# Half-step mixture-of-experts layers on both sides of a state-space layer

A Trainium2 kernel in raw Bass, and a series of changes to it. Each change is traced through the code, then its result is given.

The kernel routes tokens to experts by their top logit, gives each expert a fixed number of slots, and gathers, transforms and scatters the slot rows by indirect DMA. Between the two routed layers a batch loop computes a state-space layer with lag tables, a scan on the vector engine and matmuls on the tensor engine. Each engine has its own instruction stream: sync and gpsimd move data, scalar evacuates and normalises, vector counts, scans and rates, and tensor does the matrix products. The eight PSUM banks are reused many times under fixed numbers, for example bank 1 for group sums and bank 2 for rank sums and states. Order between the engines comes from explicit semaphores, and many of their wait values are computed from the batch, expert, slot tile or routing piece.

## The inputs

The reference program's inputs, by name, type and shape:

~~~text
L0_attn_u: float32 [8, 512, 128]
L0_attn_a_params: float32 [64]
L0_attn_B_w: float32 [128, 128]
L0_attn_C_w: float32 [128, 128]
L0_attn_D: float32 [128]
L0_ffn_gate_w: float32 [128, 8]
L0_ffn_w1: float32 [8, 128, 512]
L0_ffn_w2: float32 [8, 512, 128]
~~~

## The kernel

This version passes the check below. Parts that the changes do not touch are left out, as marked.

~~~python
import concourse.bass as bass
from concourse import mybir
from contextlib import ExitStack
def macaron_moe_ssm_kernel(nc, x_in, x_turned, a_params, b_w, c_w_turned, d_skip, gate_w, w1, w2,
                           const_center, const_early, const_late, out):
    F32, F16, BF16, I16, I32, U32 = (mybir.dt.float32, mybir.dt.float16, mybir.dt.bfloat16, mybir.dt.int16,
                                     mybir.dt.int32, mybir.dt.uint32)
    ALU, ACT, AX = mybir.AluOpType, mybir.ActivationFunctionType, mybir.AxisListType.X
    NB, SEQ, D = x_in.shape
    E, _, F = w1.shape
    P = 128
    T = NB * SEQ
    TB = SEQ // P
    NT = T // P
    CAP = 160
    SLOTS = E * CAP
    NS = SLOTS // P
    FC = F // P
    HC = FC // 2
    Q = 32
    SW = 64
    NSTRIP = SLOTS // SW
    PIECES = [[(0, NB)], [(0, 4), (4, NB - 1), (NB - 1, NB)]]
    TURNED = [(0, 4), (4, NB - 1)]
    HALF = NT // 2
    ROUTE_FROM = PIECES[1][0][1]
    PITCH = D + E
    OWN = PITCH + E
    SKIP = 2.0 * T
    EPS = 1e-5
    ctx = ExitStack()
    with ctx:
        def sb(name, shape, dt=F32):
            return ctx.enter_context(nc.sbuf_tensor(name, shape, dt))
        def sem(name):
            return ctx.enter_context(nc.semaphore(name))
        banks = ctx.enter_context(nc.psum_tensor("bank", [P, 8, 512], F32))
# ... lines 38 to 42 left out
        def part(n):
            at[0] += n
            return ce[:, at[0] - n:at[0]]
# ... lines 46 to 144 left out
        x1_dram = nc.dram_tensor("x1_scratch", [T, D], F32, kind="Internal").ap()
        x_rows = x_in.rearrange("b s d -> (b s) d")
        out_rows = out.rearrange("b s d -> (b s) d")
        def tiles(rows, b):
            return rows[b * SEQ:(b + 1) * SEQ, :].rearrange("(p c) d -> p c d", c=TB)
# ... lines 150 to 152 left out
        d_w1 = [sem(f"d_w1_{i}") for i in range(2)]
        d_w2 = [sem(f"d_w2_{i}") for i in range(2)]
        d_xt = [sem(f"d_xt{b}") for b in range(NB)]
        d_x1 = [sem(f"d_x1_{b}") for b in range(NB)]
# ... lines 157 to 162 left out
        gate_ps, gate_sb, omega_ps, tables = sem("gate_ps"), sem("gate_sb"), sem("omega_ps"), sem("tables")
        logits, rank_set, skip_set, rows_set, fin_ps, fin_sb = (sem(n) for n in (
            "logits", "rank_set", "skip_set", "rows_set", "fin_ps", "fin_sb"))
        lgT_ps, lgT_sb = sem("lgT_ps"), sem("lgT_sb")
        def piece(n, k):
            return n * len(PIECES[0]) + k
        def y_out(b):
            at_ = 3 + 2 * (b % 2)
            return banks[:, at_:at_ + 2, 0:2 * OWN].rearrange("p h (c k) -> p h c k", c=2)
        def by_half(a):
            return a.rearrange("p (h c) k -> p h c k", h=2)
        def rank_in(n, wd):
            return (bank[2][:, 0:wd * E], bank[2][:, P:P + wd * E])[n].rearrange("p (e t) -> p e t", e=E)
        def hot_parts(n, k):
            t0, t1 = (b * TB for b in PIECES[n][k])
            return [(t0, (t0 + t1) // 2), ((t0 + t1) // 2, t1)] if n == 0 else [(t0, t1)]
        def parts_before(n, k):
            return sum(len(hot_parts(m, j)) for m in range(2) for j in range(len(PIECES[m])) if (m, j) < (n, k))
        marked, ranked, rank_read, hot, placed, indexed = (sem(n) for n in ("marked", "ranked", "rank_read", "hot",
                                                                            "placed", "indexed"))
        w1c_ps, w1c_sb = sem("w1c_ps"), sem("w1c_sb")
        rated, slotT_ps, slotT_sb, slot_logits = (sem(n) for n in ("rated", "slotT_ps", "slotT_sb", "slot_logits"))
        gsd_r, lg_r, pe_r = (sem(n) for n in ("gsd_r", "lg_r", "pe_r"))
        h_ps, h_sb, eo_ps, eo_sb, row_ps, row_sb = (sem(n) for n in ("h_ps", "h_sb", "eo_ps", "eo_sb", "row_ps",
                                                                     "row_sb"))
        svar, ssd_r, srs_r, u_r = (sem(n) for n in ("svar", "ssd_r", "srs_r", "u_r"))
        uT_ps, uT_sb, b_ps, va_r, vb_r, j_ps, z_r = (sem(n) for n in ("uT_ps", "uT_sb", "b_ps", "va_r", "vb_r", "j_ps",
                                                                      "z_r"))
        zc_r, zs_r, s_ps, s_sb, y_ps, lg2_r, x2_r = (sem(n) for n in ("zc_r", "zs_r", "s_ps", "s_sb", "y_ps", "lg2_r",
                                                                      "x2_r"))
        def experts_before(j):
            return -(-(j + 1) * P // CAP)
        def tiles_before(e):
            return -(-(e + 1) * CAP // P)
        def steps(text):
            return [(word[0], int(word[1])) for word in text.split()]
        pe_steps = steps("i0 x1 i1 x2 u0 i2 d0 i3 u1 i4 l0 l1 u2 i5 d1 i6 i7 l2 l3 l4 l5 i8 i9 l6 l7 l8 l9 "
                         "u3 d2 o0 o1 u4 o2 d3 o3 u5 o4 d4 u6 o5 d5 u7 d6 o6 d7 o7 o8 o9")
# ... lines 201 to 205 left out
        def _(sp):
# ... lines 207 to 212 left out
            for i in range(2):
                h = slice(i * E // 2, (i + 1) * E // 2)
                sp.dma_start(w1s[:, h, :], w1[h].rearrange("e d f -> d e f")).then_inc(d_w1[i], 16)
                for e in range(i * E // 2, (i + 1) * E // 2):
                    sp.dma_start(w2s[:, e, :, :], w2[e].rearrange("(c p) d -> p c d", p=P)).then_inc(d_w2[i], 16)
            sp.dma_start(dcol[:, :], d_skip.rearrange("(n o) -> n o", o=1)).then_inc(d_dcol, 16)
            sp.dma_start(x1_dram, x_rows).then_inc(d_fill, 16)
# ... lines 220 to 229 left out
        def _(pool):
            links = [0]
            def link(ins):
                links[0] += 1
                ins.then_inc(pool_chain, 1)
                pool.wait_ge(pool_chain, links[0])
# ... lines 236 to 246 left out
            def gather(n):
                pool.wait_ge(indexed, n + 1)
                pool.wait_ge(pool_set, 3)
                if n == 1:
                    pool.wait_ge(d_out, 16 * NB)
                    pool.wait_ge(row_sb, NS)
                for j in range(NS):
                    pool.indirect_dma_start(xg[:, j, :], None, (x_rows, out_rows)[n],
                                            bass.IndirectOffsetOnAxis(ap=tok[:, j:j + 1], axis=0),
                                            bounds_check=T - 1, oob_is_err=False).then_inc(d_gather[j], 16)
            def scatter(n):
                if n == 0:
                    pool.wait_ge(d_fill, 16)
                for j in range(NS):
                    pool.wait_ge(row_sb, n * NS + j + 1)
                    pool.indirect_dma_start((x1_dram, out_rows)[n],
                                            bass.IndirectOffsetOnAxis(ap=tok[:, j:j + 1], axis=0),
                                            xnew[:, j, :], None,
                                            bounds_check=T - 1, oob_is_err=False).then_inc(d_scatter, 16)
            gather(0)
            scatter(0)
# ... lines 268 to 270 left out
        def _(act):
            act.dma_start(gate[:, :], gate_w).then_inc(d_gate, 16)
            act.dma_start(ce[:, :], const_early).then_inc(d_early, 16)
            act.dma_start(par[:, :], a_params.rearrange("(n o) -> n o", o=1)).then_inc(d_par, 16)
            act.wait_ge(eps_set, 1)
            nc.scalar.activation(table_load[:, 0:1], eps[:, 0:1], ACT.Sqrt)
            act.wait_ge(d_early, 16)
            nc.scalar.copy(place_no[:, :, :], iota_place.unsqueeze(2).broadcast_to([P, SW, NT])).then_inc(place_set, 1)
            for k, (b0, b1) in enumerate(TURNED):
                rows = (b1 - b0) * Q
                act.wait_ge(lgT_ps, k + 1)
                nc.scalar.copy(lgT[0:rows, k, :], bank[2 + k][0:rows, :]).then_inc(lgT_sb, 1)
            act.wait_ge(set_ps, 1)
            nc.scalar.copy(g1[:, 0:D], bank[4][:, 0:P])
            nc.scalar.copy(g2[:, 0:D], bank[4][:, P:2 * P])
            nc.scalar.copy(bwT[:, :], bank[6][:, 0:P]).then_inc(tables, 1)
            act.wait_ge(set_ps, 2)
            nc.scalar.copy(gT[:, :], bank[4][:, 0:2 * P])
            nc.scalar.copy(bwc[:, :], bank[6][:, P:2 * P]).then_inc(tables, 1)
            act.wait_ge(set_ps, 3)
            nc.scalar.copy(g1[:, D:PITCH], bank[4][:, 0:E])
            nc.scalar.copy(g2[:, D:PITCH], bank[4][:, E:2 * E])
            nc.scalar.copy(bk[:, 0, :], bank[6][:, 0:D])
            nc.scalar.copy(bq[:, :], bank[6][:, D:2 * D]).then_inc(tables, 1)
            for e in range(E):
                act.wait_ge(w1c_ps, e + 1)
                nc.scalar.copy(w1s[:, e, :], bank[e % 2][:, :]).then_inc(w1c_sb, 1)
            def slots(n):
                def slot_in(j):
                    act.wait_ge(slotT_ps, n * NS + j + 1)
                    nc.scalar.copy(xcT[:, j * P:(j + 1) * P],
                                   bank[j % 2][:, 0:P]).then_inc(slotT_sb, 1)
                def relu(e):
                    for half in range(2):
                        act.wait_ge(h_ps, n * 2 * E + 2 * e + half + 1)
                        if e >= 2:
                            act.wait_ge(eo_ps, n * E + e - 1)
                        nc.scalar.activation(hT[:, e % 2, half * HC:(half + 1) * HC, :],
                                             bank[4 + half][:, 0:HC * CAP]
                                             .rearrange("p (c s) -> p c s", c=HC), ACT.Relu).then_inc(h_sb, 1)
                for kind, i in act_steps:
                    if kind == "i":
                        slot_in(i)
                    elif kind == "g":
                        act.wait_ge(rated, n * NS + NS)
                        nc.scalar.activation(gsd[:, :], gmv[:, :, 1], ACT.Sqrt, bias=eps[:, 0:1]).then_inc(gsd_r, 1)
                        nc.scalar.activation(table_load[:, 1:2], eps[:, 0:1], ACT.Exp)
                    elif kind == "e":
                        act.wait_ge(lg_r, n + 1)
                        nc.scalar.activation(pe_[:, :, :], lg[:, :, :], ACT.Exp).then_inc(pe_r, 1)
                    else:
                        relu(i)
            slots(0)
            act.wait_ge(fin_ps, 1)
            nc.scalar.copy(bkT[:, :, :], bank[0].rearrange("p (k n) -> p k n", k=TB))
            nc.scalar.copy(kall[:, 0:2 * PITCH], bank[1][:, 0:2 * PITCH])
            nc.scalar.copy(kall[:, 2 * PITCH:4 * PITCH], bank[6][:, 0:2 * PITCH])
            nc.scalar.copy(own[:, 0:PITCH], bank[1][:, 0:PITCH])
            nc.scalar.copy(own[:, PITCH:OWN], gate_c[:, 0:E]).then_inc(fin_sb, 1)
            def deviation(b):
                act.wait_ge(svar, b + 1)
                nc.scalar.activation(ssd[:, b, :], smv[:, b, :, 1], ACT.Sqrt, bias=eps[:, 0:1]).then_inc(ssd_r, 1)
            def normalise(b):
                act.wait_ge(srs_r, b + 1)
                if b >= 2:
                    act.wait_ge(uT_ps, b - 1)
                for c in range(TB):
                    ins = nc.scalar.activation(u[:, b % 2, c, :], x1[:, b * TB + c, :], ACT.Identity,
                                               scale=srs[:, b, c:c + 1])
                ins.then_inc(u_r, 1)
            def copy_uT(b):
                act.wait_ge(uT_ps, b + 1)
                if b >= 2:
                    act.wait_ge(y_ps, b - 1)
                nc.scalar.copy(uT[:, b % 2, :], bank[0]).then_inc(uT_sb, 1)
            def copy_s(b):
                act.wait_ge(s_ps, b + 1)
                if b >= 2:
                    act.wait_ge(y_ps, b - 1)
                nc.scalar.copy(s_in[:, b % 2, :], bank[2][:, 0:P]).then_inc(s_sb, 1)
            deviation(0)
            normalise(0)
            copy_uT(0)
            deviation(1)
            normalise(1)
            deviation(2)
            for i in range(NB):
                if i + 2 < NB:
                    normalise(i + 2)
                if i + 1 < NB:
                    copy_uT(i + 1)
                copy_s(i)
# ... lines 363 to 366 left out
        def _(dve):
            links = [0]
            def link(ins):
                links[0] += 1
                ins.then_inc(dve_chain, 1)
                dve.wait_ge(dve_chain, links[0])
            V = nc.vector
# ... lines 374 to 379 left out
            V.tensor_scalar(above_bf[:, :], tri_less_one, -1.0, None, ALU.mult)
            V.scalar_tensor_tensor(under_bf[:, :], tri_less_one, 1.0, ident, ALU.add, ALU.subtract).then_inc(rank_set, 1)
            def eigenvalues():
                dve.wait_ge(omega_ps, 1)
                link(V.tensor_copy(om[:, 0:1], bank[5][:, E:E + 1]))
                link(V.tensor_tensor(om[:, 1:2], om[:, 0:1], om[:, 0:1], ALU.mult))
                link(V.tensor_scalar(om[:, 2:3], om[:, 1:2], 1.0, None, ALU.add))
                link(V.reciprocal(om[:, 3:4], om[:, 2:3]))
                link(V.tensor_scalar(om[:, 2:3], om[:, 1:2], -1.0, 1.0, ALU.mult, ALU.add))
                V.memset(ct[:, 0:1], 1.0)
                V.memset(st[:, 0:1], 0.0)
                V.tensor_tensor(ct[:, 1:2], om[:, 2:3], om[:, 3:4], ALU.mult)
                link(V.scalar_tensor_tensor(st[:, 1:2], om[:, 0:1], -2.0, om[:, 3:4], ALU.mult, ALU.mult))
            def double(c, s, first, last):
                for level in range(first, last):
                    m = 1 << level
                    V.tensor_scalar(tmp[:, 0, 0:m], s[:, 1:m + 1], s[:, m:m + 1], None, ALU.mult)
                    link(V.tensor_scalar(tmp[:, 1, 0:m], c[:, 1:m + 1], s[:, m:m + 1], None, ALU.mult))
                    V.scalar_tensor_tensor(c[:, m + 1:2 * m + 1], c[:, 1:m + 1], c[:, m:m + 1], tmp[:, 0, 0:m],
                                           ALU.mult, ALU.subtract)
                    link(V.scalar_tensor_tensor(s[:, m + 1:2 * m + 1], s[:, 1:m + 1], c[:, m:m + 1],
                                                tmp[:, 1, 0:m], ALU.mult, ALU.add))
            def group_tables():
                V.memset(c4[:, 0:1], 1.0)
                V.memset(s4[:, 0:1], 0.0)
                V.tensor_copy(c4[:, 1:2], ct[:, TB:TB + 1])
                link(V.tensor_copy(s4[:, 1:2], st[:, TB:TB + 1]))
                double(c4, s4, 0, 7)
                V.tensor_scalar(s4n[:, :], s4[:, 0:P], -1.0, None, ALU.mult)
                V.memset(z[:, 0:1], 0.0)
            def turned_tables():
                dve.wait_ge(d_dcol, 16)
                V.tensor_scalar(skip[:, 0:D], ident, dcol[:, 0:1], None, ALU.mult)
                V.tensor_scalar(skip[:, D:PITCH], gate_c[:, 0:E], dcol[:, 0:1], None, ALU.mult).then_inc(skip_set, 1)
                dve.wait_ge(tables, 3)
                for k in range(1, TB):
                    link(V.tensor_scalar(turned[:, 0:D], bq[:, :], st[:, k:k + 1], None, ALU.mult))
                    link(V.scalar_tensor_tensor(bk[:, k, :], bk[:, 0, :], ct[:, k:k + 1], turned[:, 0:D],
                                                ALU.mult, ALU.subtract))
                    link(V.tensor_scalar(turned[:, :], g2[:, :], st[:, k:k + 1], None, ALU.mult))
                    ins = V.scalar_tensor_tensor(gall[:, TB - 1 - k, :], g1, ct[:, k:k + 1], turned[:, :],
                                                 ALU.mult, ALU.subtract)
                    if k + 1 < TB:
                        link(ins)
                ins.then_inc(rows_set, 1)
            def rate(logits_in, t0, wd):
                ts = slice(t0, t0 + wd)
                def by_batch(a):
                    return a.rearrange("p (b c) e -> p b c e", c=TB)
                link(V.reduce_max(top[:, ts].rearrange("p (b c) -> p b c", c=TB), logits_in, axis=AX))
                return V.tensor_tensor(by_batch(is_top[:, ts, :]), logits_in,
                                       by_batch(top[:, ts].unsqueeze(2).broadcast_to([P, wd, E])), ALU.is_equal)
            def choose(n, k, t0, wd):
                first = PIECES[n][k][0] * TB
                ts = slice(t0, t0 + wd)
                link(V.tensor_tensor(key[:, ts, :], is_top[:, ts, :],
                                     rev_bf[:, :].unsqueeze(1).broadcast_to([P, wd, E]), ALU.mult))
                link(V.reduce_max(top_key[:, ts], key[:, ts, :], axis=AX))
                return V.tensor_tensor(chosen[n][k][:, :, t0 - first:t0 - first + wd].rearrange("p e t -> p t e"),
                                       key[:, ts, :], top_key[:, ts].unsqueeze(2).broadcast_to([P, wd, E]), ALU.is_equal)
            def plain(a, wd):
                return a[:, 0:wd * E].rearrange("p (b c e) -> p b c e", c=TB, e=E)
            def mark(n, k, parts=(True, True)):
                b0, b1 = PIECES[n][k]
                if n == 0:
                    for g, (g0, g1_) in enumerate(TURNED):
                        dve.wait_ge(logits, g + 1)
                        nb = g1_ - g0
                        turned = bank[2 + g][:, 0:TB * nb * Q].rearrange("p (c b q) -> p b c q", b=nb, q=Q)
                        ins = rate(turned[:, :, :, 0:E], g0 * TB, nb * TB)
# ... lines 450 to 466 left out
            def count_up(n, k):
                V.tensor_tensor_scan(counted[n][k][:, :, :].rearrange("p e t -> p (e t)"),
                                     restart[n][k][:, :, :].rearrange("p e t -> p (e t)"),
                                     chosen[n][k][:, :, :].rearrange("p e t -> p (e t)"), 0.0,
                                     ALU.mult, ALU.add).then_inc(marked, 1)
            def read_rank(n, k):
                b0, b1 = PIECES[n][k]
                dve.wait_ge(ranked, piece(n, k) + 1)
                V.tensor_tensor(own_count[:, :, b0 * TB:b1 * TB], rank_in(n, (b1 - b0) * TB), chosen[n][k][:, :, :],
                                ALU.mult).then_inc(rank_read, 1)
            def make_hot(n, k, parts=(True, True)):
                b0, b1 = PIECES[n][k]
                wd = (b1 - b0) * TB
# ... lines 480 to 517 left out
            def slots(n):
                def slot_in(j):
                    dve.wait_ge(d_gather[j], 16 * (n + 1))
                    link(V.bn_stats(gstat[:, j, :], xg[:, j, :]))
                    V.bn_aggr(gmv[:, j, :], gstat[:, j, :]).then_inc(rated, 1)
                def half_prob():
                    dve.wait_ge(gsd_r, n + 1)
                    link(V.reciprocal(grs[:, :], gsd[:, :]))
                    dve.wait_ge(slot_logits, n + 1)
                    link(V.tensor_tensor(lg[:, :, :], bank[2][:, 0:NS * E].rearrange("p (t e) -> p t e", e=E),
                                         grs[:, :].unsqueeze(2).broadcast_to([P, NS, E]), ALU.mult))
                    link(V.reduce_max(lgx[:, :], lg[:, :, :], axis=AX))
                    V.tensor_tensor(lg[:, :, :], lg[:, :, :], lgx[:, :].unsqueeze(2).broadcast_to([P, NS, E]),
                                    ALU.subtract).then_inc(lg_r, 1)
                def half_prob_end():
                    dve.wait_ge(pe_r, n + 1)
                    link(V.reduce_sum(psm[:, :], pe_[:, :, :], axis=AX))
                    link(V.reciprocal(prc[:, :], psm[:, :]))
                    link(V.scalar_tensor_tensor(gscale[:, :], grs[:, :], 0.5, prc[:, :], ALU.mult, ALU.mult))
                for kind, i in dve_steps:
                    if kind == "i":
                        slot_in(i)
                    elif kind == "l":
                        half_prob()
                    elif kind == "d":
                        dve.wait_ge(eo_ps, n * E + i + 1)
                        V.tensor_copy(eoT[:, i * CAP:(i + 1) * CAP], bank[6 + i % 2][:, 0:CAP]).then_inc(eo_sb, 1)
                    elif kind == "f":
                        half_prob_end()
                    else:
                        dve.wait_ge(row_ps, n * NS + i + 1)
                        V.scalar_tensor_tensor(xnew[:, i, :], bank[2 + i % 2][:, 0:P],
                                               gscale[:, i:i + 1], xg[:, i, :], ALU.mult, ALU.add).then_inc(row_sb, 1)
            eigenvalues()
            dve.wait_ge(pool_set, 1)
            for k in range(len(PIECES[0])):
                mark(0, k)
                double(ct, st, 1, 2)
                read_rank(0, k)
                make_hot(0, k)
            index(0)
            group_tables()
            turned_tables()
            slots(0)
            def stats(b):
                dve.wait_ge(d_x1[b], 16)
                for c in range(TB):
                    ins = V.bn_stats(sstat[:, b, c, :], x1[:, b * TB + c, :])
                link(ins)
                for c in range(TB):
                    ins = V.bn_aggr(smv[:, b, c, :], sstat[:, b, c, :])
                ins.then_inc(svar, 1)
            def invert(b):
                dve.wait_ge(ssd_r, b + 1)
                V.reciprocal(srs[:, b, :], ssd[:, b, :]).then_inc(srs_r, 1)
            def turn_back(b):
                dve.wait_ge(b_ps, b + 1)
                if b >= 1:
                    dve.wait_ge(j_ps, b)
                V.tensor_tensor(vb[:, :], bank[1][:, 0:P], s4[:, 0:P], ALU.mult).then_inc(vb_r, 1)
                V.tensor_tensor(va[:, :], bank[1][:, 0:P], c4[:, 0:P], ALU.mult).then_inc(va_r, 1)
            def run(b):
                dve.wait_ge(va_r, b + 1)
                dve.wait_ge(j_ps, b + 1)
                V.tensor_tensor_scan(z[:, 1:P + 1], va[:, :], bank[1][:, P:2 * P], 0.0, ALU.add, ALU.add).then_inc(z_r, 1)
                dve.wait_ge(z_r, b + 1)
                if b >= 2:
                    dve.wait_ge(s_ps, b - 1)
                V.tensor_tensor(zs[:, b % 2, :], z[:, 0:P], s4n[:, :], ALU.mult).then_inc(zs_r, 1)
                V.tensor_tensor(zc[:, b % 2, :], z[:, 0:P], c4[:, 0:P], ALU.mult).then_inc(zc_r, 1)
            def rate_rows(b):
                dve.wait_ge(y_ps, b + 1)
                link(V.tensor_tensor(by_half(lg_own[:, :, :]), y_out(b)[:, :, :, PITCH:OWN],
                                     by_half(ssd[:, b, :].unsqueeze(2).broadcast_to([P, TB, E])), ALU.mult))
                V.tensor_tensor(by_half(logits2[:, b * TB:(b + 1) * TB, :]), y_out(b)[:, :, :, D:PITCH],
                                by_half(lg_own[:, :, :]), ALU.add).then_inc(lg2_r, 1)
            def add_back(b):
                V.tensor_tensor(by_half(x2[:, b * TB:(b + 1) * TB, :]), y_out(b)[:, :, :, 0:D],
                                by_half(x1[:, b * TB:(b + 1) * TB, :]), ALU.add).then_inc(x2_r, 1)
# ... lines 597 to 632 left out
        def _(pe):
            M = nc.tensor.matmul
            def keep_warm(n, to=4):
                for _ in range(n):
                    M(bank[to][:, :], ones_bf[:, :], warm_in[:, :], start=True, stop=True)
# ... lines 638 to 640 left out
            pe.wait_ge(d_gate, 16)
            M(bank[5][:, 0:E], center[:, :], gate[:, :], start=True, stop=True).then_inc(gate_ps, 1)
            keep_warm(2)
            pe.wait_ge(gate_sb, 1)
            def omega():
                pe.wait_ge(d_early, 16)
                pe.wait_ge(d_par, 16)
                M(bank[5][:, E:E + 1], sines[0:P // 2, :], par[:, :], start=True, stop=True).then_inc(omega_ps, 1)
            def gate_turned(k):
                for j, b in enumerate(range(*TURNED[k])):
                    pe.wait_ge(d_xt[b], 16)
                    ins = M(bank[2 + k][j * Q:(j + 1) * Q, :], gate_c[:, :], xt[:, b * SEQ:(b + 1) * SEQ],
                            start=True, stop=True)
                    if b + 1 < TURNED[k][1]:
                        keep_warm(2)
                ins.then_inc(lgT_ps, 1)
            def turn_logits(k):
                rows = (TURNED[k][1] - TURNED[k][0]) * Q
                pe.wait_ge(lgT_sb, k + 1)
                for c in range(TB):
                    ins = nc.tensor.transpose(bank[2 + k][:, c * rows:(c + 1) * rows],
                                              lgT[0:rows, k, c * P:(c + 1) * P], ident[0:rows, 0:rows])
                ins.then_inc(logits, 1)
            def gate_last():
                pe.wait_ge(d_xt[NB - 1], 16)
                for c in range(TB):
                    t = (NB - 1) * TB + c
                    ins = M(bank[1][:, c * E:(c + 1) * E], xt[:, t * P:(t + 1) * P], gate_c[:, 0:E],
                            start=True, stop=True)
                ins.then_inc(logits, 1)
            def center_w1(e0, e1):
                for e in range(e0, e1):
                    if e % (E // 2) == 0:
                        pe.wait_ge(d_w1[e // (E // 2)], 16)
                    if e >= 2:
                        pe.wait_ge(w1c_sb, e - 1)
                    M(bank[e % 2][:, :], center[:, :], w1s[:, e, :], start=True, stop=True).then_inc(w1c_ps, 1)
            def rank(n, k):
                b0, b1 = PIECES[n][k]
                nb = b1 - b0
                pe.wait_ge(marked, piece(n, k) + 1)
                pe.wait_ge(rank_set, 1)
                if n == 1 and k >= 1:
                    pe.wait_ge(rank_read, piece(1, k - 1) + 1)
                q = rank_in(n, nb * TB)
                for before in range(k):
                    last = (PIECES[n][before][1] - PIECES[n][before][0]) * TB - 1
                    M(q, ones_bf[:, :], counted[n][before][:, :, last:last + 1].broadcast_to([P, E, nb * TB]),
                      start=(before == 0), stop=False)
                M(q, ident_bf[:, :], counted[n][k][:, :, :], start=(k == 0), stop=False)
                ends = counted[n][k][:, :, TB - 1::TB].unsqueeze(3).broadcast_to([P, E, nb, TB])
                by_batch = q.rearrange("p e (b c) -> p e b c", c=TB)
                if nb > 1:
                    M(by_batch[:, :, 1:nb, :], above_bf[:, :], ends[:, :, 0:nb - 1, :], start=False, stop=False)
                ins = M(by_batch, under_bf[:, :], ends, start=False, stop=True)
                ins.then_inc(ranked, 1)
            def place(n, k):
                for part_no, (t0, t1) in enumerate(hot_parts(n, k)):
                    pe.wait_ge(hot, parts_before(n, k) + part_no + 1)
                    for t in range(t0, t1):
                        ins = M(bank[7][0:SW, 0:NSTRIP], hot_place[:, :, t], hot_tok[:, :, t],
                                start=(t == 0), stop=(t == NT - 1))
                if k == len(PIECES[n]) - 1:
                    ins.then_inc(placed, 1)
            def slots(n):
                for kind, i in pe_steps:
                    if kind == "x":
                        keep_warm(i)
                    elif kind == "i":
                        pe.wait_ge(d_gather[i], 16 * (n + 1))
                        if i >= 2:
                            pe.wait_ge(slotT_sb, n * NS + i - 1)
                        elif n == 0:
                            pe.wait_ge(w1c_sb, E)
                        nc.tensor.transpose(bank[i % 2][:, 0:P], xg[:, i, :], ident)\
                            .then_inc(slotT_ps, 1)
                    elif kind == "l":
                        pe.wait_ge(slotT_sb, n * NS + i + 1)
                        pe.wait_ge(indexed, n + 1)
                        ins = M(bank[2][:, i * E:(i + 1) * E], xcT[:, i * P:(i + 1) * P], gate_c[:, 0:E],
                                start=True, stop=True)
                        if i == NS - 1:
                            ins.then_inc(slot_logits, 1)
                    elif kind == "u":
                        pe.wait_ge(slotT_sb, n * NS + tiles_before(i))
                        for half in range(2):
                            if i >= 1:
                                pe.wait_ge(h_sb, n * 2 * E + 2 * (i - 1) + half + 1)
                            for c in range(HC):
                                ch = half * HC + c
                                ins = M(bank[4 + half][:, c * CAP:(c + 1) * CAP],
                                        w1s[:, i, ch * P:(ch + 1) * P], xcT[:, i * CAP:(i + 1) * CAP],
                                        start=True, stop=True)
                            ins.then_inc(h_ps, 1)
                    elif kind == "d":
                        if n == 0 and i % (E // 2) == 0:
                            pe.wait_ge(d_w2[i // (E // 2)], 16 * (E // 2))
                        pe.wait_ge(h_sb, n * 2 * E + 2 * i + 2)
                        if i >= 2:
                            pe.wait_ge(eo_sb, n * E + i - 1)
                        for c in range(FC):
                            ins = M(bank[6 + i % 2][:, 0:CAP], w2s[:, i, c, :], hT[:, i % 2, c, :],
                                    start=(c == 0), stop=(c == FC - 1))
                        ins.then_inc(eo_ps, 1)
                    else:
                        pe.wait_ge(eo_sb, n * E + min(E, experts_before(i)))
                        if i == 0:
                            pe.wait_ge(lg_r, n + 1)
                        if i >= 2:
                            pe.wait_ge(row_sb, n * NS + i - 1)
                        nc.tensor.transpose(bank[2 + i % 2][:, 0:P], eoT[:, i * P:(i + 1) * P], ident)\
                            .then_inc(row_ps, 1)
            gate_turned(0)
            omega()
            keep_warm(2)
            turn_logits(0)
            gate_turned(1)
            keep_warm(2)
            turn_logits(1)
            gate_last()
            pe.wait_ge(d_late, 16)
            pe.wait_ge(d_bw, 16)
            pe.wait_ge(d_cw, 16)
            nc.tensor.transpose(bank[6][:, 0:P], bw[:, :], ident)
            M(bank[4][:, 0:P], basis_out, cwT[:, :], start=True, stop=True)
            M(bank[4][:, P:2 * P], basis_turned, cwT[:, :], start=True, stop=True).then_inc(set_ps, 1)
            pe.wait_ge(pool_set, 1)
            rank(0, 0)
            pe.wait_ge(tables, 1)
            M(bank[6][:, P:2 * P], bwT[:, :], center[:, :], start=True, stop=True)
            nc.tensor.transpose(bank[4][:, 0:P], g1[:, 0:D], ident)
            nc.tensor.transpose(bank[4][:, P:2 * P], g2[:, 0:D], ident).then_inc(set_ps, 1)
            keep_warm(1, 5)
            center_w1(0, 2)
            pe.wait_ge(tables, 2)
            M(bank[6][:, 0:D], basis_in[:, 0:P], bwc[:, :], start=True, stop=True)
            M(bank[6][:, D:2 * D], basis_in[:, P:2 * P], bwc[:, :], start=True, stop=True)
            M(bank[4][:, 0:E], gT[:, 0:P], gate_c[:, 0:E], start=True, stop=True)
            M(bank[4][:, E:2 * E], gT[:, P:2 * P], gate_c[:, 0:E], start=True, stop=True).then_inc(set_ps, 1)
            center_w1(2, 4)
            place(0, 0)
# ... lines 782 to 785 left out
            def lag_tables():
                pe.wait_ge(row_sb, NS)
                pe.wait_ge(rows_set, 1)
                pe.wait_ge(skip_set, 1)
                for k in range(TB):
                    nc.tensor.transpose(bank[0][:, k * P:(k + 1) * P], bk[:, k, :], ident)
                for m in range(TB):
                    k_out = bank[1 + 5 * (m // 2)][:, (m % 2) * PITCH:(m % 2 + 1) * PITCH]
                    ins = M(k_out, bk[:, m, :], g1, start=True, stop=(m > 0))
                    if m == 0:
                        M(k_out, center[:, :], skip[:, :], start=False, stop=True)
                ins.then_inc(fin_ps, 1)
            def turn_u(b):
                pe.wait_ge(u_r, b + 1)
                if b >= 1:
                    pe.wait_ge(uT_sb, b)
                for c in range(TB):
                    ins = nc.tensor.transpose(bank[0][:, c * P:(c + 1) * P], u[:, b % 2, c, :], ident)
                ins.then_inc(uT_ps, 1)
            def uT_of(b, c):
                return uT[:, b % 2, c * P:(c + 1) * P]
            def group_sum(b):
                pe.wait_ge(uT_sb, b + 1)
                if b >= 1:
                    pe.wait_ge(z_r, b)
                for c in range(TB):
                    ins = M(bank[1][:, 0:P], bkT[:, TB - 1 - c, :], uT_of(b, c), start=(c == 0), stop=(c == TB - 1))
                ins.then_inc(b_ps, 1)
            def own_rows(b):
                if b >= 2:
                    pe.wait_ge(x2_r, b - 1)
                for c in range(TB):
                    M(y_out(b)[:, c // 2, c % 2, :], uT_of(b, c), own[:, :], start=(c % 2 == 0), stop=False)
            def turn_sum(b):
                pe.wait_ge(vb_r, b + 1)
                pe.wait_ge(va_r, b + 1)
                M(bank[1][:, P:2 * P], turn, vb[:, :], start=True, stop=True).then_inc(j_ps, 1)
            def cross_rows(b):
                y = y_out(b)
                def lags(m0, m1):
                    return kall[:, m0 * PITCH:(m1 + 1) * PITCH].rearrange("p (m k) -> p m k", k=PITCH)
                M(y[:, 0, 1, 0:PITCH], uT_of(b, 0), lags(1, 1)[:, 0, :], start=False, stop=False)
                M(y[:, 1, :, 0:PITCH], uT_of(b, 0), lags(2, 3), start=False, stop=False)
                M(y[:, 1, :, 0:PITCH], uT_of(b, 1), lags(1, 2), start=False, stop=False)
                M(y[:, 1, 1, 0:PITCH], uT_of(b, 2), lags(1, 1)[:, 0, :], start=False, stop=False)
            def state_in(b):
                pe.wait_ge(zs_r, b + 1)
                pe.wait_ge(zc_r, b + 1)
                if b >= 1:
                    pe.wait_ge(s_sb, b)
                if b == ROUTE_FROM + 2:
                    pe.wait_ge(rank_read, piece(1, 0) + 1)
                M(bank[2][:, 0:P], turn, zs[:, b % 2, :], start=True, stop=False)
                M(bank[2][:, 0:P], ident, zc[:, b % 2, :], start=False, stop=True).then_inc(s_ps, 1)
            def state_rows(b):
                pe.wait_ge(s_sb, b + 1)
                y = y_out(b)
                M(y[:, 0, :, 0:PITCH], s_in[:, b % 2, :], gall[:, 0:2, :], start=False, stop=True)
                M(y[:, 1, :, 0:PITCH], s_in[:, b % 2, :], gall[:, 2:4, :], start=False, stop=True).then_inc(y_ps, 1)
            lag_tables()
            keep_warm(20)
# ... lines 847 to 872 left out
def shape_constants(np, P, E, SW, NSTRIP, NT):
# ... lines 874 to 882 left out
    early = np.concatenate([
        eye, sines,
        (n[:, None] <= n[None, :]).astype(float) - 1.0,
        np.tile(E - np.arange(E), (P, 1)), np.tile(np.arange(SW), (P, 1)), np.tile(np.arange(NSTRIP), (P, 1)),
# ... lines 887 to 901 left out
def kernel(**inputs):
# ... lines 903 to 917 left out
    args = [nc.dram_tensor(n, a.shape, mybir.dt.from_np(a.dtype), kind="ExternalInput").ap()
            for n, a in arrays.items()]
    out = nc.dram_tensor("out", shape, mybir.dt.float32, kind="ExternalOutput").ap()
# ... lines 921 to 924 left out
~~~

## The check

Each version is built for the chip and then run in the instruction-level simulator with its race detector on. The run must end, and the outputs must be finite and agree with the reference within bounds. A version can fail by a data race (a PSUM bank conflict among them), a semaphore race, a deadlock, NaN or inf, wrong values, a read of memory that it has not written, or a refusal by the build. The simulator fills memory that was never written with NaN and refuses most reads of bytes that still belong to an earlier tile.

## Change 1, to the kernel above

~~~diff
--- before.py
+++ after.py
@@ -172,7 +172,7 @@
         def by_half(a):
             return a.rearrange("p (h c) k -> p h c k", h=2)
         def rank_in(n, wd):
-            return (bank[2][:, 0:wd * E], bank[2][:, P:P + wd * E])[n].rearrange("p (e t) -> p e t", e=E)
+            return (bank[2][:, 0:wd * E], bank[1][:, P:P + wd * E])[n].rearrange("p (e t) -> p e t", e=E)
         def hot_parts(n, k):
             t0, t1 = (b * TB for b in PIECES[n][k])
             return [(t0, (t0 + t1) // 2), ((t0 + t1) // 2, t1)] if n == 0 else [(t0, t1)]
@@ -347,7 +347,7 @@
                 act.wait_ge(s_ps, b + 1)
                 if b >= 2:
                     act.wait_ge(y_ps, b - 1)
-                nc.scalar.copy(s_in[:, b % 2, :], bank[2][:, 0:P]).then_inc(s_sb, 1)
+                nc.scalar.copy(s_in[:, b % 2, :], bank[2][:, P:2 * P]).then_inc(s_sb, 1)
             deviation(0)
             normalise(0)
             copy_uT(0)
@@ -688,11 +688,13 @@
                     M(q, ones_bf[:, :], counted[n][before][:, :, last:last + 1].broadcast_to([P, E, nb * TB]),
                       start=(before == 0), stop=False)
                 M(q, ident_bf[:, :], counted[n][k][:, :, :], start=(k == 0), stop=False)
-                ends = counted[n][k][:, :, TB - 1::TB].unsqueeze(3).broadcast_to([P, E, nb, TB])
-                by_batch = q.rearrange("p e (b c) -> p e b c", c=TB)
-                if nb > 1:
-                    M(by_batch[:, :, 1:nb, :], above_bf[:, :], ends[:, :, 0:nb - 1, :], start=False, stop=False)
-                ins = M(by_batch, under_bf[:, :], ends, start=False, stop=True)
+                def ends(b):
+                    at_ = b * TB + TB - 1
+                    return counted[n][k][:, :, at_:at_ + 1].broadcast_to([P, E, TB])
+                for b in range(1, nb):
+                    M(q[:, :, b * TB:(b + 1) * TB], above_bf[:, :], ends(b - 1), start=False, stop=False)
+                for b in range(nb):
+                    ins = M(q[:, :, b * TB:(b + 1) * TB], under_bf[:, :], ends(b), start=False, stop=(b == nb - 1))
                 ins.then_inc(ranked, 1)
             def place(n, k):
                 for part_no, (t0, t1) in enumerate(hot_parts(n, k)):
~~~

The second routing's rank_in moves to bank[1] from column P, copy_s reads bank[2][:, P:2 * P], and rank's batch matmuls are issued per batch. Two things are to be checked: whether rank's sums in bank[1] stay clear of group_sum and turn_sum until read_rank has read them, and whether copy_s reads the columns that state_in writes before raising s_ps.

`rank_in(1, wd)` now lies in `bank[1]` from column P. The batch loop uses that bank too: `group_sum` and `turn_sum` write it, and `turn_back` and `run` read it on the vector engine. `rank(1, 0)` waits for `marked` at 2 and `rank_set` at 1; with k = 0 it waits for no `rank_read`. `state_in(6)` needs `rank_read` at 2, and so `ranked` at 2, which puts `rank(1, 0)` ahead of it, beside batch 6. `turn_back(6)` waits for `b_ps` at 7 and `j_ps` at 6, and `rank` raises neither. Unless the left-out loop lines put `rank(1, 0)` before `group_sum(6)`, its read of `bank[1][:, 0:P]` into `vb` has no order against the `under_bf` matmuls. Disjoint columns do not help, because two engines may not use one bank in one quadrant together. The race is here. `turn_sum(6)` also writes the rank sums' own columns without waiting for `rank_read`.

`state_in` writes `bank[2][:, 0:P]` and raises `s_ps`, while `copy_s` reads `bank[2][:, P:2 * P]`. `s_in` never receives the state, so values are wrong from batch 0. That is seen only at the final comparison, and the race stops the run earlier.

Verdict: it fails with a data race.

Result: the version failed with a data race.

~~~text
PsumBankConflict: PSUM bank conflict (core 0): DVE READ(bank) and the earlier PE WRITE(bank) both use PSUM bank 1, partitions 0-31, and nothing orders them: the earlier instruction is PE instruction #413 and engine DVE is only synchronized with PE instructions through #403. Two engines may not access one 2048-byte PSUM bank within the same 32-partition quadrant at the same time, reads included and whether or not their bytes overlap (here partitions 0-127 on PE and 0-127 on DVE): the bank is one single-ported RAM per partition and the hardware does not arbitrate. On trn2 the NEFF runs to completion and NRT reports TRAINIUM_NC_ERROR_TYPE_PSUM_COLLISION (NRT_EXEC_COMPLETED_WITH_ERR, code 1004), a colliding read can return corrupted data and a colliding Activation or DVE write is mostly dropped; measured for every pairing of a PE write, an Activation read or write and a DVE read or write in one block, clean across quadrants and across banks. Order the two with a semaphore wait, or put them on different banks. (neuron-cc's scheduler fences such pairs, in a pass concourse does not run; Tile serializes the accesses to each PSUM bank.)
[cut]
~~~

## Change 2, to the kernel above

~~~diff
--- before.py
+++ after.py
@@ -688,11 +688,13 @@
                     M(q, ones_bf[:, :], counted[n][before][:, :, last:last + 1].broadcast_to([P, E, nb * TB]),
                       start=(before == 0), stop=False)
                 M(q, ident_bf[:, :], counted[n][k][:, :, :], start=(k == 0), stop=False)
-                ends = counted[n][k][:, :, TB - 1::TB].unsqueeze(3).broadcast_to([P, E, nb, TB])
-                by_batch = q.rearrange("p e (b c) -> p e b c", c=TB)
-                if nb > 1:
-                    M(by_batch[:, :, 1:nb, :], above_bf[:, :], ends[:, :, 0:nb - 1, :], start=False, stop=False)
-                ins = M(by_batch, under_bf[:, :], ends, start=False, stop=True)
+                def ends(b):
+                    at_ = b * TB + TB - 1
+                    return counted[n][k][:, :, at_:at_ + 1].broadcast_to([P, E, TB])
+                for b in range(1, nb):
+                    M(q[:, :, b * TB:(b + 1) * TB], above_bf[:, :], ends(b - 1), start=False, stop=False)
+                for b in range(nb):
+                    ins = M(q[:, :, b * TB:(b + 1) * TB], under_bf[:, :], ends(b), start=False, stop=(b == nb - 1))
                 ins.then_inc(ranked, 1)
             def place(n, k):
                 for part_no, (t0, t1) in enumerate(hot_parts(n, k)):
~~~

In rank, the two matmuls that add batch totals across all batches become one matmul per batch, each on its own columns of q. Two things are to be checked: whether ends(b - 1) and ends(b) add to each batch's columns the same totals as the broadcast ends did, and whether every column of q is a finished sum when the last matmul, alone with stop=True, raises ranked.

The broadcast `ends` held `counted[n][k]` at column `b * TB + TB - 1` for every batch b, repeated `TB` times. `ends(b)` takes that one column and broadcasts it to `[P, E, TB]`. The old `above_bf` matmul put entries 0 to `nb - 2` on batches 1 to `nb - 1`; the new loop puts `ends(b - 1)` on columns `b * TB` to `(b + 1) * TB` for the same b. The `under_bf` loop covers all nb batches, each with its own `ends(b)`. For nb = 1 the first loop is empty, as the old `if nb > 1` was. Every column receives the same terms.

The first matmul, `ones_bf` when k is above 0 and `ident_bf` otherwise, spans all of q with `start=True`. All later ones have `start=False` and add, and `stop` changes no stored sum. Piece (1, 0), with nb = 4, issues 1 + 3 + 4 matmuls. The Trainium skill, "TensorE: Matmul & The Clock Gate", states that matmuls start and complete in program order. The last one, for `b == nb - 1`, alone carries `ranked`, so `read_rank` finds every batch summed.

Verdict: it passes the check.

Result: the version passed the check.

## Change 3, to the kernel above

~~~diff
--- before.py
+++ after.py
@@ -280,10 +280,15 @@
                 rows = (b1 - b0) * Q
                 act.wait_ge(lgT_ps, k + 1)
                 nc.scalar.copy(lgT[0:rows, k, :], bank[2 + k][0:rows, :]).then_inc(lgT_sb, 1)
+            def centered(e0, e1):
+                for e in range(e0, e1):
+                    act.wait_ge(w1c_ps, e + 1)
+                    nc.scalar.copy(w1s[:, e, :], bank[5 * (e % 2)][:, :]).then_inc(w1c_sb, 1)
             act.wait_ge(set_ps, 1)
             nc.scalar.copy(g1[:, 0:D], bank[4][:, 0:P])
             nc.scalar.copy(g2[:, 0:D], bank[4][:, P:2 * P])
             nc.scalar.copy(bwT[:, :], bank[6][:, 0:P]).then_inc(tables, 1)
+            centered(0, 2)
             act.wait_ge(set_ps, 2)
             nc.scalar.copy(gT[:, :], bank[4][:, 0:2 * P])
             nc.scalar.copy(bwc[:, :], bank[6][:, P:2 * P]).then_inc(tables, 1)
~~~

A function centered is added on the scalar engine, copying centred w1s experts out of bank[5 * (e % 2)], and is called for experts 0 and 1 before the wait for set_ps at 2. Two things are to be checked: whether centered reads the bank that center_w1 writes for each expert, and whether w1c_sb, also incremented by the loop over range(E), still counts what center_w1 and slots wait for.

`center_w1` writes expert e to `bank[e % 2]`: expert 0 to bank 0 and expert 1 to bank 1. `centered` reads `bank[5 * (e % 2)]`: bank 0 for expert 0, but bank 5 for expert 1. Bank 5 holds the product of `keep_warm(1, 5)`, issued just before `center_w1(0, 2)`, so `w1s[:, 1, :]` takes that product. The copy is ordered behind `w1c_ps` at 2, so this wrong value raises no race.

`centered(0, 2)` raises `w1c_sb` to 2, and the loop over `range(E)` starts again at expert 0, for E + 2 increments in all. `center_w1(2, 4)` waits for `w1c_sb` at 1 before it writes expert 2 to bank 0, and `centered` has already met that. The loop's own copy of expert 0 waits only for `w1c_ps` at 1, long reached, and reads bank 0 again. No semaphore orders that scalar read against the expert 2 matmul. The Trainium skill, "PSUM — Partial Sum Buffer", calls two engines on one bank and quadrant at once a collision, so this pair is a race. `slots`, waiting for `w1c_sb` at E, is also released two copies early, at a later point.

Verdict: it fails with a data race.

Result: the version failed with a data race.

~~~text
PsumBankConflict: PSUM bank conflict (core 0): Activation READ(bank) and the earlier PE WRITE(bank) both use PSUM bank 0, partitions 0-31, and nothing orders them: the earlier instruction is PE instruction #60 and engine Activation is only synchronized with PE instructions through #59. Two engines may not access one 2048-byte PSUM bank within the same 32-partition quadrant at the same time, reads included and whether or not their bytes overlap (here partitions 0-127 on PE and 0-127 on Activation): the bank is one single-ported RAM per partition and the hardware does not arbitrate. On trn2 the NEFF runs to completion and NRT reports TRAINIUM_NC_ERROR_TYPE_PSUM_COLLISION (NRT_EXEC_COMPLETED_WITH_ERR, code 1004), a colliding read can return corrupted data and a colliding Activation or DVE write is mostly dropped; measured for every pairing of a PE write, an Activation read or write and a DVE read or write in one block, clean across quadrants and across banks. Order the two with a semaphore wait, or put them on different banks. (neuron-cc's scheduler fences such pairs, in a pass concourse does not run; Tile serializes the accesses to each PSUM bank.)
[cut]
~~~
